# Graph attention layer followed by a quantised gated feed-forward block

A Trainium2 kernel in raw Bass, and a series of changes to it. Each change is traced through the code, then its result is given.

The kernel normalises 384 rows of 1,024 features and streams 56 weight chunks through `stage`, the first 52 of them on through `ring`. ACT rounds each chunk to its high part, GPSIMD or the vector engine takes the low remainder, and PE runs three matmul passes per product, with `w_high`, `w_low` and `w_used` ordering the slots. Three edge lists come back from DRAM as `tables` and are copied over `mask_flat`; for each head pair, PE fills score banks, the vector engine adds the mask, ACT takes exponentials, and the turned probabilities weigh the values. A quantised gate, up and down block follows, whose left output columns are computed directly by rows and whose right columns are computed transposed and turned back. Counting semaphores order every hand-over between engines, and the eight PSUM banks are reused under those counts.

## The inputs

The reference program's inputs, by name, type and shape:

~~~text
x: float32 [384, 1024]
src: int32 [6528]
dst: int32 [6528]
edge_type_5: int32 [6528]
L0_gnn_edge_type_weights: float32 [4]
L0_gnn_wq: float32 [1024, 1024]
L0_gnn_bq: float32 [1024]
L0_gnn_wk: float32 [1024, 1024]
L0_gnn_bk: float32 [1024]
L0_gnn_wv: float32 [1024, 1024]
L0_gnn_bv: float32 [1024]
L0_gnn_wiq: float32 [1024, 1024]
L0_gnn_biq: float32 [1024]
L0_gnn_wik: float32 [1024, 1024]
L0_gnn_bik: float32 [1024]
L0_gnn_wiv: float32 [1024, 1024]
L0_gnn_biv: float32 [1024]
L0_gnn_wo: float32 [1024, 1024]
L0_gnn_bo: float32 [1024]
L0_ffn_clip_x: float32 [1]
L0_ffn_clip_down: float32 [1]
L0_ffn_w_gate: float32 [352, 1024]
L0_ffn_w_up: float32 [352, 1024]
L0_ffn_w_down: float32 [1024, 352]
~~~

## The kernel

This version passes the check below. Parts that the changes do not touch are left out, as marked.

~~~python
from contextlib import ExitStack
import concourse.bass as bass
from concourse import mybir
F32 = mybir.dt.float32
F32R = mybir.dt.float32r
BF16 = mybir.dt.bfloat16
F16 = mybir.dt.float16
I32 = mybir.dt.int32
I8 = mybir.dt.int8
ALU = mybir.AluOpType
ACT = mybir.ActivationFunctionType
X_AXIS = mybir.AxisListType.X
AXES = (X_AXIS, mybir.AxisListType.XY)
P = 128
N = 384
NT = N // P
C = 1024
KT = C // P
D = 64
HC = C // 2
E = 6528
EC = 56
GROUPS = 13
LISTS = 3
PER_LIST = E // P // LISTS
I_F = 352
I_TILES = [(0, P), (P, P), (2 * P, I_F - 2 * P)]
IT = len(I_TILES)
RING = 4
STAGE = 4
PIECES = [slice(q * C // 4, (q + 1) * C // 4) for q in range(4)]
CV, CIV, CQ, CK, CPAIR, CO = 0, 8, 16, 24, 32, 48
CHUNKS = 56
BACK = 31
AHEAD = 2
TURNED_BACK = (4, 5, 6, 7)
MAGIC = 1.5 * 2.0 ** 23
HALF = 1536.0
HALF_BITS = 0x6600
NO_EDGE = -1e30
LEAST_WEIGHT = 1e-30
QMAX = 127.0
LN_EPS = 1e-5
ROOT_C = 32.0
SCALE = 1.0 / D ** 0.5
BIAS_V, BIAS_Q, BIAS_K, BIAS_IQ, BIAS_IK, BIAS_IV = (KT * i for i in range(6))
def gnn_ffn(nc, x, weights, biases, bias_o, edge_cols, edge_rows, edge_w, clips,
            w_gate_up, w_down, codes, out):
    with ExitStack() as ctx:
        def sb(name, shape, dt):
            return ctx.enter_context(nc.sbuf_tensor(name, shape, dt))
        def sem(name):
            return ctx.enter_context(nc.semaphore(name))
        X = sb("X", [P, NT, C], F32)
        XT = [sb(f"XT{i}", [P, KT, N], F32R) for i in range(2)]
        AT = [sb(f"AT{i}", [P, KT, N], F32R) for i in range(2)]
        QT = [sb(f"QT{i}", [P, KT, N], F32R) for i in range(2)]
        V2 = sb("V2", [P, NT, C], F32)
        stage = sb("stage", [P, STAGE, C], F32)
        ring = [sb(f"ring{i}", [P, RING, C], F32R) for i in range(2)]
        scratch = sb("scratch", [P, 3 * NT * N], F32)
        PT = [[sb(f"PT{h}{i}", [P, NT, N], F32R) for i in range(2)] for h in range(2)]
        Q2 = [[sb(f"Q2{b}{i}", [P, N], F32R) for i in range(2)] for b in range(2)]
        K2 = [sb(f"K2{i}", [P, N], F32R) for i in range(2)]
        ROWS = [slice(h * D, h * D + D) for h in range(2)]
        VA = [sb(f"VA{h}", [P, NT, P], F32R) for h in range(2)]
        guT = sb("guT", [P, KT, 2 * I_F], BF16)
        wdN = sb("wdN", [P, KT, I_F], BF16)
        ident = sb("ident", [P, P], F32)
        wide = sb("wide", [P, 5 * P], BF16)
# ... lines 71 to 73 left out
        bounds = sb("bounds", [P, 4], F32)
        bias = sb("bias", [P, 6 * KT], F32)
        edges = sb("edges", [P, 3, EC], I32)
        erow = sb("erow", [2 * EC, P], I32)
        rows = sb("rows", [2 * EC, P], F16)
        sel = sb("sel", [2 * EC, EC], F16)
        later = sb("later", [P, 8, P], BF16)
        turner = sb("turner", [P, P], F16)
        minus = sb("minus", [P, 1], F32)
        eps = sb("eps", [P, 1], F32)
        unclip = sb("unclip", [P, 1], F32)
        scaled_inv = sb("scaled_inv", [P, NT], F32)
        fsc = sb("fsc", [P, 3, 2 * 4, 2], F32)
# ... lines 87 to 101 left out
        PS = ctx.enter_context(nc.psum_tensor("PS", [P, 8, HC], F32))
        PROJ, TPOSE, OUT = 0, 2, 1
        def score_bank(p, h, m):
            return 2 + h * NT + m if p < 7 else 2 + (2 * m + h) % 4
        def turn_bank(p, h, m):
            return 2 + h * NT + m if p < 7 else 2 + (h * NT + m) % 4
        INNER_V = ((7, 6, 5), (0, 1, 4))
        KEYS = 4
# ... lines 110 to 113 left out
        FFN_BUF = (2, 0, 1, 2, 0, 1, 0, 1)
        FFN_LANDED = (32, 32, 32, 48, 64, 64, 96, 80)
        SM = [scratch[:, h * NT * N:(h + 1) * NT * N].rearrange("p (t n) -> p t n", t=NT) for h in range(2)]
# ... lines 117 to 136 left out
        DN_BANK = (6, 2, 0)
        wdT = stage[:, 2:4, :].rearrange("p s c -> p (s c)").bitcast(BF16)[:, 0:IT * C].rearrange("p (i c) -> p i c", i=IT)
        def dn_ps(i):
            return PS[:, DN_BANK[i], :].bitcast(BF16)
        WO, GATE, UP, DOWN, RED = ((0, 6), (7, 4), (5, (2, 4))), (2, 5, 1), (0, 7, 3), ((6, 2, 3, 4), (0, 5, 1, 7)), (5, 4)
        DIRECT, SPREAD = (5, 1, 7), 2
        TURNED = ((1, 0, 7), (3, 6, 4))
        V_BANK = (7, 6, 0, 1, 0, 1, 0, 1)
        FIRST = (4, 5, 6, 0, 1, 2, 3, 7)
        def x_turned(k):
            return PS[:, k, 0:N].rearrange("p (m n) -> p m n", m=NT) if k < 7 else PS[:, 4:4 + NT, N:HC]
        xt_tile = [[XT[i][:, k, :].rearrange("p (m n) -> p m n", m=NT) for k in range(KT)] for i in range(2)]
        def wo_chunk(c):
            if c < RING:
                return [ring[i][:, c, :] for i in range(2)]
            area, at_c = (QT, (c - RING) * C) if c < 7 else (AT, 0)
            return [area[i][:, :, :].rearrange("p k n -> p (k n)")[:, at_c:at_c + C] for i in range(2)]
        def turned(hf, m):
            return PS[:, TURNED[hf][m], :].rearrange("p (k n) -> p k n", k=4)
# ... lines 156 to 168 left out
        var_ready = sem("var_ready")
        root_ready = sem("root_ready")
        y_ready = sem("y_ready")
        t_full = sem("t_full")
        t_high = sem("t_high")
        t_low = sem("t_low")
        proj_high = sem("proj_high")
        proj_low = sem("proj_low")
        acc_free = sem("acc_free")
        rows_ready = sem("rows_ready")
        cols_ready = sem("cols_ready")
        blank_ready = sem("blank_ready")
        kind_ready = sem("kind_ready")
# ... lines 182 to 208 left out
        o_low = sem("o_low")
        soft_in = sem("soft_in")
        red_t = sem("red_t")
        red_b = sem("red_b")
        wo_full = sem("wo_full")
        mean_ready = sem("mean_ready")
        inv_ready = sem("inv_ready")
        centred = sem("centred")
        x_scaled = sem("x_scaled")
        t_ready = sem("t_ready")
        y_scaled = sem("y_scaled")
        xq_ready = sem("xq_ready")
        yt_full = sem("yt_full")
# ... lines 222 to 239 left out
        class Chain:
            def __init__(self, eng, s):
                self.eng, self.sem, self.n = eng, s, 0
            def link(self, ins):
                ins.then_inc(self.sem, 1)
                self.n = self.n + 1
            def join(self):
                self.eng.wait_ge(self.sem, self.n)
            def step(self, ins):
                self.link(ins)
                self.join()
        block = ctx.enter_context(nc.Block())
        @block.sync
        def _(sp):
            def load(c, slot):
                sp.dma_start(stage[:, slot, :], weights[bass.ds(c, 1), :, :].rearrange("c p n -> p (c n)")
                             ).then_inc(stage_in[slot], 16)
            def load_ffn(s, taken):
                if taken:
                    sp.wait_ge(ffn_evac, taken)
                i, j = s // 4, s % 4
                buf = FFN_BUF[s]
                if j < IT:
                    sp.dma_start(gu_in[buf], w_gate_up[IT * i + j:IT * i + j + 1, :, :].rearrange(
                        "s p (b n) -> p (s b) n", b=2)).then_inc(ffn_in[buf], 16)
                sp.dma_start(dn_in[buf], w_down[s:s + 1, :, :].rearrange("s p n -> p (s n)")
                             ).then_inc(ffn_in[buf], 16)
            for t in range(NT):
                sp.dma_start(X[:, t, :], x[t * P:(t + 1) * P, :]).then_inc(x_in[t], 16)
            for c in range(STAGE):
                load(c, c)
            sp.wait_ge(blank_ready, 1)
            for b in range(LISTS):
                sp.dma_start(codes[b].rearrange("(m p n) -> p m n", m=NT, p=P), blank.to_broadcast([P, NT, N])
                             ).then_inc(codes_blank[b], 16)
            def chunks(first, last):
                with sp.Fori(first // STAGE, last // STAGE) as i:
                    for j in range(STAGE):
                        sp.wait_ge(w_low, STAGE * i + (j - STAGE + 1))
                        load(STAGE * i + j, j)
            def next_chunk(c):
                sp.wait_ge(w_low, c - STAGE + 1)
                load(c, c % STAGE)
            sp.wait_ge(t_full, KT)
            load_ffn(0, 0)
            load_ffn(1, 0)
            next_chunk(4)
            load_ffn(2, 0)
            next_chunk(5)
            for c in range(6, 10):
                next_chunk(c)
            for c in range(10, 13):
                next_chunk(c)
            load_ffn(3, 1)
            next_chunk(13)
            load_ffn(4, 2)
            load_ffn(5, 3)
            next_chunk(14)
            next_chunk(15)
            load_ffn(6, 4)
            next_chunk(16)
            load_ffn(7, 5)
            for c in range(17, 20):
                next_chunk(c)
            chunks(20, CHUNKS)
            for m in range(NT):
                sp.wait_ge(row_out, m + 1)
                sp.dma_start(out[m * P:(m + 1) * P, 0:HC], X[:, m, 0:HC]).then_inc(out_done, 16)
            sp.wait_ge(out_done, 16 * (NT + 2))
        @block.gpsimd
        def _(pool):
            pool.memset(ident[:, :], 0.0).then_inc(consts, 1)
            pool.memset(wide[:, :], 0.0).then_inc(consts, 1)
            pool.memset(tri[:, :], 1.0).then_inc(consts, 1)
            pool.memset(minus[:, :], -HALF).then_inc(consts, 1)
# ... lines 315 to 330 left out
            pool.affine_select(out=turner[:, :], in_=turner[:, :], compare_op=ALU.not_equal, fill=1.0,
                               base=0, pattern=[[-1, P]], channel_multiplier=1).then_inc(consts, 1)
            pool.memset(blank, 0.0).then_inc(blank_ready, 1)
            chain = Chain(pool, pool_chain)
            chain.step(pool.affine_select(out=sel[:, :], in_=sel[:, :], compare_op=ALU.not_equal, fill=float(N),
# ... lines 336 to 338 left out
            SRC, DST, KEY, TYP, NEG, VAL, SPARE = range(7)
# ... lines 340 to 359 left out
            def low(c, slot):
                pool.wait_ge(w_high, c + 1)
                for piece in PIECES:
                    ins = pool.tensor_tensor(ring[1][:, slot, piece], stage[:, slot % STAGE, piece],
                                             ring[0][:, slot, piece].bitcast(F32), ALU.subtract)
                ins.then_inc(w_low, 1)
            pool.wait_ge(y_ready, NT + 1)
            for c in range(CIV + 1):
                low(c, c % RING)
            edge_values()
            low(CIV + 1, (CIV + 1) % RING)
            pool.wait_ge(place_ready, 1)
            for i in range(PER_LIST):
# ... lines 373 to 392 left out
            def spare_low(c):
                pool.wait_ge(w_high, c + 1)
                high, low_part = wo_chunk(c - CO)
                pool.tensor_tensor(low_part, stage[:, c % STAGE, :], high.bitcast(F32), ALU.subtract).then_inc(w_low, 1)
            def pair_v(u):
                for h, r in enumerate(ROWS):
                    if u:
                        pool.wait_ge(o_full, 2 * u + h - 1)
                    pool.tensor_copy(VA[h][:, :, r], V2[:, :, u * P + h * D:u * P + h * D + D]).then_inc(vp_high, 1)
                    pool.wait_ge(vp_high, 2 * u + h + 1)
                    pool.sem_inc(vp_seen, 1)
                    pool.tensor_tensor(VA[h][:, :, ROWS[1 - h]], V2[:, :, u * P + h * D:u * P + h * D + D],
                                       VA[h][:, :, r].bitcast(F32), ALU.subtract).then_inc(vp_low, 1)
            pair_v(0)
            for c in range(CPAIR + 4, 40):
# ... lines 408 to 413 left out
            low(50, 2)
            low(51, 3)
            spare_low(52)
            pair_v(7)
            for c in range(53, CHUNKS):
                spare_low(c)
            for m in range(NT):
                pool.wait_ge(row_scaled, m + 1)
                pool.tensor_tensor(X[:, m, 0:HC], row_part[m], X[:, m, 0:HC], ALU.add).then_inc(row_out, 1)
        @block.scalar
        def _(act):
            chain = Chain(act, act_chain)
            act.dma_start(edges[:, :, :], edge_cols).then_inc(edges_in, 16)
            act.dma_start(erow[:, :], edge_rows).then_inc(edges_in, 16)
            act.dma_start(bias[:, :], biases).then_inc(small_in, 16)
            act.dma_start(ew[:, 0, :], edge_w.rearrange("(a n) -> a n", a=1).to_broadcast([P, 4])
                          ).then_inc(small_in, 16)
# ... lines 431 to 434 left out
            def high(c2, c, slot):
                act.wait_ge(stage_in[slot % STAGE], 16 * (c2 + 1))
                act.wait_ge(w_used, c + 1)
                act.activation(ring[0][:, slot, :], stage[:, slot % STAGE, :], ACT.Copy).then_inc(w_high, 1)
            def spare_high(c):
                act.wait_ge(stage_in[c % STAGE], 16 * (c // STAGE + 1))
                act.wait_ge(w_used, RING + (CO if c == CHUNKS - 1 else CO - 1))
                act.activation(wo_chunk(c - CO)[0], stage[:, c % STAGE, :], ACT.Copy).then_inc(w_high, 1)
            def t_take(tau, bank, dst):
                act.wait_ge(t_full, tau + 1)
                act.activation(dst, PS[:, bank, 0:N], ACT.Copy).then_inc(t_high, 1)
            def root(var, m):
                act.activation(rs[:, 1, m:m + 1], var, ACT.Sqrt, scale=0.25, bias=eps[:, 0:1]).then_inc(root_ready, 1)
            act.wait_ge(var_ready, 1)
            root(mv[:, 0, 1:2], 0)
            act.wait_ge(x_in[1], 16)
# ... lines 451 to 484 left out
            for s in range(8):
# ... lines 486 to 496 left out
                act.activation(AT[0][:, s, :], PS[:, V_BANK[s], 0:N], ACT.Identity,
                               bias=bias[:, BIAS_V + s:BIAS_V + s + 1]).then_inc(proj_high, 1)
            for s in range(8):
                high((s + CIV + AHEAD) // STAGE, s + CIV + AHEAD, (s + AHEAD) % RING)
# ... lines 501 to 514 left out
            def q_high(t):
                act.wait_ge(w_used, 2 * t + (RING + CPAIR + 1))
                act.activation(Q2[t % 2][0][:, :], PS[:, PROJ, 0:N], ACT.Identity,
                               bias=bias[:, BIAS_IQ + t:BIAS_IQ + t + 1]).then_inc(proj_high, 1)
            def k_high(t):
                act.wait_ge(w_used, 2 * t + (RING + CPAIR + 2))
                act.activation(K2[0][:, :], PS[:, PROJ + (t < 2), 0:N], ACT.Identity,
                               bias=bias[:, BIAS_IK + t:BIAS_IK + t + 1]).then_inc(proj_high, 1)
            def exps(p, h):
                act.wait_ge(greatest_in, 2 * p + h + 1)
                for m in range(NT):
                    ins = act.activation(SM[h][:, m, :], SM[h][:, m, :], ACT.Exp, scale=-1.0,
                                         bias=smx[:, 0, h * NT + m:h * NT + m + 1],
                                         accum_out=smx[:, 2, h * NT + m:h * NT + m + 1])
                ins.then_inc(exp_done, 1)
            def o_take(u, h):
                r = slice(h * D, h * D + D)
                act.wait_ge(o_full, 2 * u + h + 1)
                act.activation(XT[0][r, u, :], PS[r, OUT, 0:N], ACT.Identity,
                               bias=bias[r, BIAS_IV + u:BIAS_IV + u + 1]).then_inc(o_high, 1)
            def probs_high(u, h):
                for m in range(NT):
                    t_take(6 * u + (KT + h * NT + m), turn_bank(u, h, m), PT[h][0][:, m, :])
            def pair_high(c):
                high(c // STAGE, c, c % RING)
# ... lines 540 to 616 left out
            def down_take(i):
                iw = I_TILES[i][1]
                act.wait_ge(down_full, i + 1)
                act.activation(wdT[0:iw, i, :], dn_ps(i)[0:iw, :], ACT.Copy).then_inc(down_ready, 1)
# ... lines 621 to 636 left out
        def _(pe):
            pe.sem_inc(w_used, RING)
            pe.wait_ge(consts, 11)
            def keep_clock(n, columns=slice(0, N), bank=0):
                for _ in range(n):
                    pe.matmul(PS[:, bank, columns], wide[:, 0:P], wide[:, 0:columns.stop - columns.start],
                              start=True, stop=True)
# ... lines 644 to 655 left out
            def passes(outs, lhs, rhs, start, stop):
                for n, (a, b) in enumerate(((0, 0), (0, 1), (1, 0))):
                    ins = pe.matmul(outs, lhs[a], rhs[b], start=start and n == 0, stop=stop and n == 2,
                                    skip_group_check=True)
                return ins
            def begin(c, a):
                pe.wait_ge(w_low, c + 1)
                if a is not None:
                    pe.wait_ge(proj_low, a + 1)
# ... lines 665 to 670 left out
            def finish(ins):
                ins.then_inc(w_used, 1)
            def project(c, a, slot, src):
                begin(c, a)
                finish(part(slot, slot % 2, src, range(KT)))
# ... lines 676 to 700 left out
                def rest(n):
                    k = FIRST[n]
                    if s == 0:
                        pe.wait_ge(t_low, 2 + n + 1)
                    pe.matmul(outs, w[0][:, k, :], XT[1][:, k, :], start=False, stop=False, skip_group_check=True)
                def low_weight(n):
                    k = FIRST[n]
                    return pe.matmul(outs, w[1][:, k, :], XT[0][:, k, :], start=False, stop=n == KT - 1,
                                     skip_group_check=True)
# ... lines 710 to 737 left out
            for c in range(8):
                i, j = c // 4, c % 4
                pe.wait_ge(w_low, CIV + c + 1)
                if i == 0:
                    pe.wait_ge(proj_low, 2 * j + 4)
                w = [ring[s][:, c % RING, :].rearrange("p (k o) -> p k o", k=2) for s in range(2)]
                for m in range(NT):
                    if c == 0 and m == 2:
                        pe.wait_ge(key_used, 13)
                    if c == 4 and m == 0:
                        pe.wait_ge(proj_low, 8 + 2)
                    for k2 in range(2):
                        k = 2 * j + k2
# ... lines 751 to 762 left out
            with pe.Fori(0, 2) as i:
                for j in range(4):
                    project(4 * i + (CK + j), 4 * i + (16 + j), j, XT)
            def score(p, tiles):
                for m in tiles:
                    for n, (a, b) in enumerate(((0, 0), (0, 1), (1, 0))):
                        for h, r in enumerate(ROWS):
                            ins = pe.matmul(PS[:, score_bank(p, h, m), 0:N], Q2[p % 2][a][r, m * P:(m + 1) * P],
                                            K2[b][r, :], start=n == 0, stop=n == 2)
                            if n == 2:
                                ins.then_inc(s_full[h], 1)
            def turn_probs(u, h):
                pe.wait_ge(p_ready, 2 * u + h + 1)
                for m in range(NT):
                    if u == 7 and (h, m) > (1, 0):
                        pe.wait_ge(t_low, 2 + KT + 6 * u + m)
                    for n in range(NT):
                        ins = pe.transpose(PS[:, turn_bank(u, h, m), n * P:(n + 1) * P],
                                           SM[h][:, n, m * P:(m + 1) * P], ident[:, :])
                    ins.then_inc(t_full, 1)
# ... lines 783 to 792 left out
            def pair_part(c, ks, bank=0):
                return part(c % RING, bank, QT if c % 2 == 0 else AT, ks)
            def pair_project(c, bank=0):
                finish(pair_part(c, range(KT), bank))
            project(32, 24, 0, QT)
            project(33, 25, 1, AT)
            begin(34, 26)
            pair_part(34, range(0, 6))
            pe.wait_ge(proj_low, 2 + 26)
            score(0, range(NT))
            finish(pair_part(34, range(6, 8)))
            begin(35, 27)
            pair_project(35, 1)
            turn_probs(0, 0)
            turn_probs(0, 1)
            begin(36, 28)
            pair_project(36)
            pe.wait_ge(proj_low, 2 + 28)
            weigh(0, 0)
            for u in range(5):
                pe.wait_ge(proj_low, 2 + 2 * u + 28)
                pe.wait_ge(t_low, 2 + KT + 6 * u + 6)
                score(u + 1, range(NT))
# ... lines 816 to 878 left out
            def turn_y(m, hf):
                pe.wait_ge(y_scaled, m + 1 if m < NT - 1 else NT + hf)
                for k in range(4):
                    kc = 4 * hf + k
                    ins = pe.transpose(turned(hf, m)[:, k, :], V2[:, m, kc * P:(kc + 1) * P], ident[:, :])
                ins.then_inc(yt_full, 1)
            def spread_max(n, at_col, turns):
                pe.wait_ge(red_t, turns)
                pe.transpose(PS[:, RED[n], 0:P], gmx[:, at_col:at_col + 1].to_broadcast([P, P]), ident[:, :]
                             ).then_inc(red_b, 1)
# ... lines 889 to 897 left out
            turn_y(1, 0)
            turn_y(1, 1)
            pe.wait_ge(x_added, 2 * NT)
            keep_clock(12, red_columns, RED[0])
            spread_max(0, 2, NT)
            turn_y(2, 0)
            pe.wait_ge(scale_ready, 1)
            keep_clock(2, red_columns, WO[2][1][0])
            turn_y(2, 1)
            def gate_up(g, i, ks, ms=slice(0, N)):
                i0, iw = I_TILES[i]
                for k in ks:
                    ins = pe.matmul(PS[0:iw, (GATE, UP)[g][i], ms], guT[:, k, g * I_F + i0:g * I_F + i0 + iw],
                                    xqT[:, k, ms], start=(k == 0 and ms.start == 0), stop=(k == KT - 1 and ms.stop == N),
                                    skip_group_check=True)
                return ins
            tile_columns = [slice(m * P, (m + 1) * P) for m in range(NT)]
            low_half, high_half = range(4), range(4, KT)
            for part in range(2):
                pe.wait_ge(xq_ready, part + 1)
                for i in range(IT):
                    if i == 2:
                        pe.wait_ge(t_ready, 2)
                    gate_up(0, i, low_half[2 * part:2 * part + 2], tile_columns[0])
            for i in range(2):
                pe.wait_ge(t_ready, i + 3)
                gate_up(1, i, low_half, tile_columns[0])
            pe.wait_ge(xq_ready, 3)
            for i in range(IT):
                gate_up(0, i, low_half, tile_columns[1])
            pe.wait_ge(t_ready, 5)
            gate_up(1, 2, low_half, tile_columns[0])
            for i in range(IT):
                gate_up(1, i, low_half, tile_columns[1])
            pe.wait_ge(xq_ready, 4)
            for g in range(2):
                for i in range(IT):
                    gate_up(g, i, low_half, tile_columns[2])
            for m in range(NT):
                pe.wait_ge(xq_ready, m + 5)
                ins = gate_up(0, 0, high_half, tile_columns[m])
            ins.then_inc(gu_full, 1)
            for i in range(IT):
                for g in range(2):
                    if (g, i) != (0, 0):
                        gate_up(g, i, high_half).then_inc(gu_full, 1)
            for i, (i0, iw) in enumerate(I_TILES):
                if i == 1:
                    pe.wait_ge(sig_ready, 1)
                if i == 2:
                    pe.wait_ge(up_seen, 1)
                for s in range(KT):
                    ins = pe.transpose(dn_ps(i)[0:iw, s * P:(s + 1) * P], wdN[:, s, i0:i0 + iw], wide[:, 2 * P:3 * P])
# ... lines 951 to 954 left out
            def down_in(i):
                pe.wait_ge(down_ready, max(i + 1, 2))
                pe.wait_ge(hq_ready, i + 1)
            def direct(m, i):
                iw = I_TILES[i][1]
                ins = pe.matmul(PS[:, DIRECT[m], :], hq[0:iw, i, m * P:(m + 1) * P], wdT[0:iw, i, 0:HC],
                                start=(i == 0), stop=(i == IT - 1), skip_group_check=True)
                if i == IT - 1:
                    ins.then_inc(row_full, 1)
            def down(n):
                j = TURNED_BACK[n]
                for i, (_, iw) in enumerate(I_TILES):
                    ins = pe.matmul(PS[:, DOWN[0][n], 0:N], wdT[0:iw, i, j * P:(j + 1) * P], hq[0:iw, i, :],
                                    start=(i == 0), stop=(i == IT - 1), skip_group_check=True)
                ins.then_inc(d_full, 1)
            def turn_back(n):
                pe.wait_ge(d_scaled, n + 1)
                if n:
                    pe.wait_ge(row_scaled, n)
                for m in range(NT):
                    ins = pe.transpose(PS[:, DOWN[1][n], m * P:(m + 1) * P], down_t[n][:, m * P:(m + 1) * P], ident[:, :])
                ins.then_inc(back_full, 1)
            for i in range(IT):
                down_in(i)
                for m in range(NT):
                    direct(m, i)
            down(0)
            down(1)
            down(2)
            turn_back(0)
            down(3)
            for n in range(1, 4):
                turn_back(n)
        @block.vector
        def _(dve):
            chain = Chain(dve, dve_chain)
            dve.sem_inc(t_low, 2)
            dve.sem_inc(proj_low, 2)
            def root_first(var, m):
                chain.link(dve.tensor_scalar(rs[:, 0, m:m + 1], var, LN_EPS, 0.25, ALU.add, ALU.mult))
            def root_turn(n, m):
                dve.wait_ge(root_ready, n)
                chain.link(dve.reciprocal(rs[:, 4, m:m + 1], rs[:, 1, m:m + 1]))
            def root_next(m):
                chain.link(dve.scalar_tensor_tensor(rs[:, 3, m:m + 1], rs[:, 4, m:m + 1], rs[:, 0, m:m + 1],
                                                    rs[:, 1, m:m + 1], ALU.mult, ALU.add))
            def root_last(m):
                chain.link(dve.reciprocal(rs[:, 2, m:m + 1], rs[:, 3, m:m + 1]))
            def norm(m, cs=slice(0, C)):
                dve.tensor_scalar(V2[:, m, cs], X[:, m, cs], mv[:, m, 0:1], rs[:, 2, m:m + 1],
                                  ALU.subtract, ALU.mult).then_inc(y_ready, 1)
            dve.wait_ge(x_in[0], 16)
            for g in range(2):
                chain.link(dve.bn_stats(stats[:, 0, g, :], X[:, 0, g * HC:(g + 1) * HC]))
            chain.join()
            dve.bn_aggr(mv[:, 0, :], stats[:, 0, :, :].rearrange("p a b -> p (a b)")).then_inc(var_ready, 1)
            dve.wait_ge(var_ready, 1)
            root_first(mv[:, 0, 1:2], 0)
            root_turn(1, 0)
# ... lines 1014 to 1043 left out
            def t_rest(tau, bank, high, low):
                dve.wait_ge(t_high, tau + 1)
                dve.tensor_tensor(low, PS[:, bank, 0:N], high.bitcast(F32), ALU.subtract).then_inc(t_low, 1)
# ... lines 1047 to 1049 left out
            SRC, DST, KEY, TYP, NEG, VAL = range(6)
            def tile_low(a, k, b, dst, col):
                dve.wait_ge(proj_high, a + 1)
                at_k = [dst[s][:, bass.ds(k, 1), :].rearrange("p k n -> p (k n)") for s in range(2)]
                dve.scalar_tensor_tensor(at_k[1], PS[:, PROJ + b, 0:N], bias[:, bass.ds(col, 1)],
                                         at_k[0].bitcast(F32), ALU.add, ALU.subtract).then_inc(proj_low, 1)
# ... lines 1056 to 1083 left out
            def low(c):
                dve.wait_ge(w_high, c + 1)
                dve.tensor_tensor(ring[1][:, c % RING, :], stage[:, c % STAGE, :], ring[0][:, c % RING, :].bitcast(F32),
                                  ALU.subtract).then_inc(w_low, 1)
            def kind_weights():
                dve.wait_ge(soft_in, 1)
                chain.step(dve.scalar_tensor_tensor(ew[:, 4, :], ew[:, 0, :], 0.0, ew[:, 3, :], ALU.max, ALU.add))
                dve.tensor_scalar(ew[:, 5, :], ew[:, 4, :], 1.0 / SCALE, LEAST_WEIGHT, ALU.mult, ALU.max
                                  ).then_inc(kind_ready, 1)
# ... lines 1093 to 1113 left out
            for s in range(8):
                low(CQ + 2 + s)
                if s < 2 * NT:
                    m, cs = s // 2, slice(s % 2 * HC, (s % 2 + 1) * HC)
                    dve.tensor_tensor(X[:, m, cs], X[:, m, cs], bo_bc[:, cs], ALU.add).then_inc(bo_added, 1)
                tile_low(s + 8, s, s % 2, QT, s + BIAS_Q)
            dve.wait_ge(soft_in, 2)
# ... lines 1121 to 1123 left out
            chain.step(dve.tensor_scalar(clip[:, 2, :], clip[:, 3, :], 1.0 / QMAX, None, ALU.mult))
            def k_tile(s):
                if CK + 2 + s < BACK:
                    low(CK + 2 + s)
                tile_low(s + 16, s, s % 2, AT, s + BIAS_K)
            def edge_base():
                for b in range(LISTS):
                    dve.wait_ge(codes_blank[b], 16)
                dve.wait_ge(kind_ready, 1)
                chain.link(dve.tensor_scalar(diag[:, :], ident[:, :], 0.0, NO_EDGE, ALU.is_equal, ALU.mult))
                chain.step(dve.memset(mask_flat, NO_EDGE))
                for m in range(NT):
                    chain.link(dve.scalar_tensor_tensor(mask[:, m, m * P:(m + 1) * P], ident[:, :], ew[:, 5, 3:4],
                                                        diag[:, :], ALU.mult, ALU.add))
                chain.join()
            def edges_over(b):
                dve.wait_ge(code_back[b], 16)
                chain.step(dve.copy_predicated(mask_flat, tables[b].bitcast(I32), tables[b]))
            for s in range(5):
                k_tile(s)
                if s == 1:
                    edge_base()
            edges_over(0)
            k_tile(5)
            edges_over(1)
            k_tile(6)
            edges_over(2)
            k_tile(7)
            def q_low(t):
                dve.wait_ge(proj_high, 2 * t + 25)
                dve.scalar_tensor_tensor(Q2[t % 2][1][:, :], PS[:, PROJ, 0:N], bias[:, BIAS_IQ + t:BIAS_IQ + t + 1],
                                         Q2[t % 2][0][:, :].bitcast(F32), ALU.add, ALU.subtract).then_inc(proj_low, 1)
            def k_low(t):
                dve.wait_ge(proj_high, 2 * t + 26)
                dve.scalar_tensor_tensor(K2[1][:, :], PS[:, PROJ + (t < 2), 0:N], bias[:, BIAS_IK + t:BIAS_IK + t + 1],
                                         K2[0][:, :].bitcast(F32), ALU.add, ALU.subtract).then_inc(proj_low, 1)
            def masked(p, h, tiles):
                for m in tiles:
                    dve.wait_ge(s_full[h], NT * p + m + 1)
                    dve.sem_inc(s_seen, 1)
                    ins = dve.tensor_tensor_reduce(SM[h][:, m, :], PS[:, score_bank(p, h, m), 0:N], mask[:, m, :],
                                                   -SCALE, 3e38, ALU.add, ALU.min,
                                                   smx[:, 0, h * NT + m:h * NT + m + 1])
                    if (p, m) == (7, 0):
                        ins.then_inc(s_free, 1)
                    if m == NT - 1:
                        ins.then_inc(greatest_in, 1)
# ... lines 1171 to 1183 left out
                dve.tensor_tensor(XT[1][r, u, :], PS[ROWS[1 - h], OUT, 0:N], XT[1][r, u, :].bitcast(F32), ALU.add
                                  ).then_inc(o_low, 1)
            def probs_low(u, h):
                for m in range(NT):
                    t_rest(6 * u + (KT + h * NT + m), turn_bank(u, h, m), PT[h][0][:, m, :], PT[h][1][:, m, :])
            q_low(0)
            k_low(0)
            masked(0, 0, range(NT))
            masked(0, 1, range(NT))
            normalise(0, 0)
            q_low(1)
            normalise(0, 1)
            k_low(1)
# ... lines 1197 to 1223 left out
            def greatest(n):
                dve.wait_ge(red_b, n + 1)
                chain.step(dve.tensor_reduce(gmx[:, 9 + n:10 + n], PS[:, RED[n], 0:P], X_AXIS, ALU.max))
                return dve.reciprocal(gmx[:, 11 + n:12 + n], gmx[:, 9 + n:10 + n])
            most, least, over, under = (smx[:, c, :] for c in range(4))
            for m in range(NT):
# ... lines 1230 to 1237 left out
                for n, cs, acc in parts:
# ... lines 1239 to 1241 left out
                    dve.wait_ge(wo_full, t + 1)
                    dve.sem_inc(s_seen, 1)
                    dve.tensor_tensor_reduce(X[:, m, cs], acc, X[:, m, cs], 1.0, -3e38,
                                             ALU.add, ALU.max, to).then_inc(x_added, 1)
                    dve.wait_ge(x_added, t + 1)
                    chain.link(dve.bn_stats(last_stats[:, n, :] if m == NT - 1 else stats[:, m, n, :], X[:, m, cs]))
                    if t == 2 * NT:
                        chain.join()
                        dve.bn_aggr(mv[:, m, :], last_stats[:, :, :].rearrange("p a b -> p (a b)")).then_inc(var_ready, 1)
                    chain.link(dve.tensor_reduce(low_to, X[:, m, cs], X_AXIS, ALU.min))
                    if t == 2 * NT - 1:
                        chain.join()
                        chain.link(dve.tensor_tensor(most[:, t:t + 1], most[:, t - 1:t], to, ALU.max))
                        chain.link(dve.tensor_tensor(least[:, t:t + 1], least[:, t - 1:t], low_to, ALU.min))
                chain.join()
                if m < NT - 1:
                    dve.bn_aggr(mv[:, m, :], stats[:, m, :, :].rearrange("p a b -> p (a b)")).then_inc(var_ready, 1)
                dve.wait_ge(var_ready, 2 + m + 1)
                if m < NT - 1:
                    dve.tensor_scalar(nmean[:, m:m + 1], mean, -1.0, None, ALU.mult).then_inc(mean_ready, 1)
                root_first(mv[:, m, 1:2], m)
                t = 2 * m
                high_two, low_two = ((most[:, t:t + 1], least[:, t:t + 1]) if m < NT - 1 else
                                     (bounds[:, 0:1], bounds[:, 1:2]))
                chain.link(dve.tensor_scalar(over[:, m:m + 1], high_two, most[:, t + 1:t + 2], mean,
                                             ALU.max, ALU.subtract))
                chain.link(dve.tensor_scalar(under[:, m:m + 1], low_two, least[:, t + 1:t + 2], mean,
                                             ALU.min, ALU.subtract))
                root_turn(NT + m + 1, m)
                chain.join()
                chain.link(dve.scalar_tensor_tensor(over[:, m:m + 1], under[:, m:m + 1], -1.0, over[:, m:m + 1],
                                                    ALU.mult, ALU.max))
                root_next(m)
                chain.join()
                root_last(m)
                chain.join()
                inv = rs[:, 2, m:m + 1]
                if m:
                    dve.wait_ge(red_t, m)
                    dve.scalar_tensor_tensor(gmx[:, m:m + 1], over[:, m:m + 1], inv, gmx[:, m - 1:m],
                                             ALU.mult, ALU.max).then_inc(red_t, 1)
                else:
                    dve.tensor_tensor(gmx[:, m:m + 1], over[:, m:m + 1], inv, ALU.mult).then_inc(red_t, 1)
                dve.tensor_scalar(scaled_inv[:, m:m + 1], inv, unclip[:, 0:1], None, ALU.mult).then_inc(inv_ready, 1)
            def last_y(hf):
                cs = slice(hf * HC, (hf + 1) * HC)
                dve.tensor_scalar(V2[:, NT - 1, cs], X[:, NT - 1, cs], mv[:, NT - 1, 0:1], scaled_inv[:, NT - 1:NT],
                                  ALU.subtract, ALU.mult).then_inc(y_scaled, 1)
            dve.wait_ge(inv_ready, NT)
            dve.wait_ge(y_scaled, NT - 1)
# ... lines 1292 to 1294 left out
            def widen(src, dst):
                return dve.tensor_copy(dst, src)
            for part in range(2):
                ks = slice(2 * part, 2 * part + 2)
                dve.wait_ge(t_ready, part + 1)
                widen(unit_q[0][:, ks, :], xqT[:, ks, 0:P]).then_inc(xq_ready, 1)
            for u in range(1, 2 * NT):
                hf, m = u // NT, u % NT
                dve.wait_ge(t_ready, u + 2)
                widen(unit_q[u], xqT[:, 4 * hf:4 * hf + 4, m * P:(m + 1) * P]).then_inc(xq_ready, 1)
                if u == NT:
                    dve.wait_ge(x_scaled, 1)
                    dve.tensor_scalar(wsc[:, :, :], fsc[:, 1, :, 0].rearrange("p (g i) -> p g i", g=2), gmx[:, 9:10],
                                      clip[:, 2, 0:1], ALU.mult, ALU.mult).then_inc(scales_ready, 1)
            for i, (_, iw) in enumerate(I_TILES):
                sg, ht = sig[0:iw, i, :], hid[0:iw, i, :]
                dve.wait_ge(sig_ready, i + 1)
                dve.wait_ge(gu_full, 2 * i + 2)
                dve.scalar_tensor_tensor(ht, PS[0:iw, UP[i], 0:N], wsc[0:iw, 1, i:i + 1], sg,
                                         ALU.mult, ALU.mult).then_inc(up_seen, 1)
                dve.wait_ge(up_seen, i + 1)
                chain.link(dve.tensor_reduce(gmx[0:iw, 4 + i:5 + i], ht, X_AXIS, ALU.max, apply_absolute_value=True))
                if i == 1:
                    chain.join()
                    chain.link(dve.tensor_scalar(gmx[:, 7:8], gmx[:, 4:5], gmx[:, 5:6], clip[:, 2, 1:2], ALU.max, ALU.mult))
            chain.join()
            dve.scalar_tensor_tensor(gmx[:, 8:9], gmx[:, 6:7], clip[:, 2, 1:2], gmx[:, 7:8], ALU.mult, ALU.max
                                     ).then_inc(red_t, 1)
            greatest(1).then_inc(h_scale, 1)
            dve.tensor_scalar(dsc[:, :], fsc[:, 1, :, 1], gmx[:, 10:11], None, ALU.mult).then_inc(dsc_ready, 1)
            dve.wait_ge(h_scale, 1)
            chain.step(dve.tensor_scalar(hid_q[0], hid[:, 0, :], gmx[:, 12:13], None, ALU.mult))
            widen(hid_q[0], hq[:, 0, :]).then_inc(hq_ready, 1)
            for i, (_, iw) in enumerate(I_TILES[1:], 1):
                dve.wait_ge(ht_ready, i)
                widen(hid_q[i][0:iw, :], hq[0:iw, i, :]).then_inc(hq_ready, 1)
            dve.wait_ge(scale_ready, 1)
            for m in range(NT):
                dve.wait_ge(row_full, m + 1)
                dve.scalar_tensor_tensor(row_part[m], PS[:, DIRECT[m], :], gmx[:, 10:11], row_scale, ALU.mult, ALU.mult
                                         ).then_inc(row_scaled, 1)
            for n, j in enumerate(TURNED_BACK):
                cs = slice(j * P, (j + 1) * P)
                dve.wait_ge(back_full, n + 1)
                dve.tensor_tensor(X[:, :, cs], PS[:, DOWN[1][n], 0:N].rearrange("p (m n) -> p m n", m=NT), X[:, :, cs],
                                  ALU.add).then_inc(y_out, 1)
NAMES = ["x", "weights", "biases", "bias_o", "edge_cols", "edge_rows", "edge_w", "clips",
         "w_gate_up", "w_down"]
# ... lines 1343 to 1346 left out
    def tiles(w):
        return np.asarray(w).reshape(KT, P, KT, P).transpose(0, 3, 2, 1).reshape(KT, P, C)
    def halves(w):
        return np.asarray(w).reshape(2, HC, 4, 2, P).transpose(0, 2, 4, 3, 1).reshape(8, P, C)
# ... lines 1351 to 1369 left out
def kernel(**inputs):
# ... lines 1371 to 1375 left out
    args = [nc.dram_tensor(f"in_{n}", arrays[f"in_{n}"].shape, mybir.dt.from_np(arrays[f"in_{n}"].dtype),
                           kind="ExternalInput").ap() for n in NAMES]
    out = nc.dram_tensor("out", (N, C), F32, kind="ExternalOutput").ap()
    codes = [nc.dram_tensor(f"codes{b}", (N * N,), F32, kind="Internal").ap() for b in range(LISTS)]
# ... lines 1380 to 1383 left out
~~~

## The check

Each version is built for the chip and then run in the instruction-level simulator with its race detector on. The run must end, and the outputs must be finite and agree with the reference within bounds. A version can fail by a data race (a PSUM bank conflict among them), a semaphore race, a deadlock, NaN or inf, wrong values, a read of memory that it has not written, or a refusal by the build. The simulator fills memory that was never written with NaN and refuses most reads of bytes that still belong to an earlier tile.

## Change 1, to the kernel above

~~~diff
--- before.py
+++ after.py
@@ -140,6 +140,7 @@
             return PS[:, DN_BANK[i], :].bitcast(BF16)
         WO, GATE, UP, DOWN, RED = ((0, 6), (7, 4), (5, (2, 4))), (2, 5, 1), (0, 7, 3), ((6, 2, 3, 4), (0, 5, 1, 7)), (5, 4)
         DIRECT, SPREAD = (5, 1, 7), 2
+        ROW_PIECES = (slice(0, HC // 2), slice(HC // 2, HC))
         TURNED = ((1, 0, 7), (3, 6, 4))
         V_BANK = (7, 6, 0, 1, 0, 1, 0, 1)
         FIRST = (4, 5, 6, 0, 1, 2, 3, 7)
@@ -303,9 +304,10 @@
                 next_chunk(c)
             chunks(20, CHUNKS)
             for m in range(NT):
-                sp.wait_ge(row_out, m + 1)
-                sp.dma_start(out[m * P:(m + 1) * P, 0:HC], X[:, m, 0:HC]).then_inc(out_done, 16)
-            sp.wait_ge(out_done, 16 * (NT + 2))
+                for n, cs in enumerate(ROW_PIECES):
+                    sp.wait_ge(row_out, 2 * m + n + 1)
+                    sp.dma_start(out[m * P:(m + 1) * P, cs], X[:, m, cs]).then_inc(out_done, 16)
+            sp.wait_ge(out_done, 16 * (2 * NT + 2))
         @block.gpsimd
         def _(pool):
             pool.memset(ident[:, :], 0.0).then_inc(consts, 1)
@@ -419,7 +421,8 @@
                 spare_low(c)
             for m in range(NT):
                 pool.wait_ge(row_scaled, m + 1)
-                pool.tensor_tensor(X[:, m, 0:HC], row_part[m], X[:, m, 0:HC], ALU.add).then_inc(row_out, 1)
+                for cs in ROW_PIECES:
+                    pool.tensor_tensor(X[:, m, cs], row_part[m][:, cs], X[:, m, cs], ALU.add).then_inc(row_out, 1)
         @block.scalar
         def _(act):
             chain = Chain(act, act_chain)
@@ -976,15 +979,15 @@
                 ins.then_inc(back_full, 1)
             for i in range(IT):
                 down_in(i)
-                for m in range(NT):
+                for m in range(2):
                     direct(m, i)
             down(0)
-            down(1)
-            down(2)
-            turn_back(0)
-            down(3)
-            for n in range(1, 4):
+            for i in range(IT):
+                direct(2, i)
+            for n in range(3):
+                down(n + 1)
                 turn_back(n)
+            turn_back(3)
         @block.vector
         def _(dve):
             chain = Chain(dve, dve_chain)
@@ -1139,16 +1142,13 @@
             def edges_over(b):
                 dve.wait_ge(code_back[b], 16)
                 chain.step(dve.copy_predicated(mask_flat, tables[b].bitcast(I32), tables[b]))
-            for s in range(5):
+            for s in range(7):
                 k_tile(s)
                 if s == 1:
                     edge_base()
             edges_over(0)
-            k_tile(5)
+            k_tile(7)
             edges_over(1)
-            k_tile(6)
-            edges_over(2)
-            k_tile(7)
             def q_low(t):
                 dve.wait_ge(proj_high, 2 * t + 25)
                 dve.scalar_tensor_tensor(Q2[t % 2][1][:, :], PS[:, PROJ, 0:N], bias[:, BIAS_IQ + t:BIAS_IQ + t + 1],
@@ -1245,9 +1245,6 @@
                                              ALU.add, ALU.max, to).then_inc(x_added, 1)
                     dve.wait_ge(x_added, t + 1)
                     chain.link(dve.bn_stats(last_stats[:, n, :] if m == NT - 1 else stats[:, m, n, :], X[:, m, cs]))
-                    if t == 2 * NT:
-                        chain.join()
-                        dve.bn_aggr(mv[:, m, :], last_stats[:, :, :].rearrange("p a b -> p (a b)")).then_inc(var_ready, 1)
                     chain.link(dve.tensor_reduce(low_to, X[:, m, cs], X_AXIS, ALU.min))
                     if t == 2 * NT - 1:
                         chain.join()
~~~

The change splits output rows into `ROW_PIECES`, reorders `direct`, `down` and `turn_back`, moves the `edges_over` calls and drops the one for list 2, and removes the `bn_aggr` at `t == 2 * NT`. Two things are to be checked: whether `mask_flat` receives all `LISTS` tables before `masked` reads it, and whether `mv` and `var_ready` are supplied for the last row tile.

`edges_over(b)` pairs `dve.wait_ge(code_back[b], 16)` with the predicated copy of `tables[b]` into `mask_flat`. `LISTS` is 3. The new sequence calls it for 0 and 1, and the call for 2 is deleted together with its wait. In the kernel above that wait stood before `masked(0, 0, range(NT))` on the vector engine. From there `greatest_in`, `exps`, `turn_probs` and `t_full` carried it to ACT's `probs_high` copies into `PT`.

Now that path carries `code_back[0]` and `code_back[1]` only. The DMA that fills `tables[2]` ends on `code_back[2]`, and the attention stage starts without having waited for it. The lines that place `tables` are left out; where `PT` takes over a table's memory, the transfer's write and ACT's copy are unordered, which is a data race. The mask also lacks the third list.

For the last row tile, `if m < NT - 1` skips the other `bn_aggr`. The first two tiles bring `var_ready` to 4, while `dve.wait_ge(var_ready, 2 + m + 1)` asks for 5. That wait would never end, but it stands after all attention, so the race is met first.

Verdict: it fails with a data race.

Result: the version failed with a data race.

~~~text
RaceCondition: Single-core race (core 0)
WRITE(PT00) without proper synchronization with prior op WRITE(PT00) that updates code_back2 to 16, but this WRITE only waited on code_back2 >= 0. The prior op is SDMA packets on SWDGE queue 0 (qPoolDynamic) engines 0,1,2,3,4,5,6,7,8,9,10,11,12,13,14,15 (#53 on engine 0).
Prior Instruction I-496 :  PL DMACopy wait:S[scattered2]>=272 out=[dt.float32@PT00_set:[[1152, 128], [384, 3], [1, 384]]] in=[dt.float32@codes2_set:[[384, 128], [49152, 3], [1, 384]]] queue=qPoolDynamic mode=Copy oob_is_err=True cce_op=AluOpType.bypass single_packet=False ant_dge_precooked=False  update:S[code_back2]+=16
[cut]
~~~

## Change 2, to the kernel above

~~~diff
--- before.py
+++ after.py
@@ -140,6 +140,7 @@
             return PS[:, DN_BANK[i], :].bitcast(BF16)
         WO, GATE, UP, DOWN, RED = ((0, 6), (7, 4), (5, (2, 4))), (2, 5, 1), (0, 7, 3), ((6, 2, 3, 4), (0, 5, 1, 7)), (5, 4)
         DIRECT, SPREAD = (5, 1, 7), 2
+        UP_PIECES = ((slice(0, N),), (slice(0, N),), (slice(0, 2 * P), slice(2 * P, N)))
         TURNED = ((1, 0, 7), (3, 6, 4))
         V_BANK = (7, 6, 0, 1, 0, 1, 0, 1)
         FIRST = (4, 5, 6, 0, 1, 2, 3, 7)
@@ -212,6 +213,8 @@
         red_b = sem("red_b")
         wo_full = sem("wo_full")
         mean_ready = sem("mean_ready")
+        lowest_in = sem("lowest_in")
+        reach_in = sem("reach_in")
         inv_ready = sem("inv_ready")
         centred = sem("centred")
         x_scaled = sem("x_scaled")
@@ -417,6 +420,14 @@
             pair_v(7)
             for c in range(53, CHUNKS):
                 spare_low(c)
+            most, least, over, under = (smx[:, c, :] for c in range(4))
+            m, t = NT - 1, 2 * NT - 1
+            pool.wait_ge(var_ready, 2 + NT)
+            pool.tensor_scalar(over[:, m:m + 1], bounds[:, 0:1], most[:, t:t + 1], mv[:, m, 0:1],
+                               ALU.max, ALU.subtract).then_inc(reach_in, 1)
+            pool.wait_ge(lowest_in, 1)
+            pool.tensor_scalar(under[:, m:m + 1], bounds[:, 1:2], least[:, t:t + 1], mv[:, m, 0:1],
+                               ALU.min, ALU.subtract).then_inc(reach_in, 1)
             for m in range(NT):
                 pool.wait_ge(row_scaled, m + 1)
                 pool.tensor_tensor(X[:, m, 0:HC], row_part[m], X[:, m, 0:HC], ALU.add).then_inc(row_out, 1)
@@ -930,17 +941,18 @@
             for i in range(IT):
                 gate_up(1, i, low_half, tile_columns[1])
             pe.wait_ge(xq_ready, 4)
-            for g in range(2):
-                for i in range(IT):
-                    gate_up(g, i, low_half, tile_columns[2])
-            for m in range(NT):
-                pe.wait_ge(xq_ready, m + 5)
-                ins = gate_up(0, 0, high_half, tile_columns[m])
-            ins.then_inc(gu_full, 1)
             for i in range(IT):
                 for g in range(2):
-                    if (g, i) != (0, 0):
-                        gate_up(g, i, high_half).then_inc(gu_full, 1)
+                    gate_up(g, i, low_half, tile_columns[2])
+                if i == 0:
+                    for m in range(NT):
+                        pe.wait_ge(xq_ready, m + 5)
+                        ins = gate_up(0, 0, high_half, tile_columns[m])
+                    ins.then_inc(gu_full, 1)
+                else:
+                    gate_up(0, i, high_half).then_inc(gu_full, 1)
+                for ms in UP_PIECES[i]:
+                    gate_up(1, i, high_half, ms).then_inc(gu_full, 1)
             for i, (i0, iw) in enumerate(I_TILES):
                 if i == 1:
                     pe.wait_ge(sig_ready, 1)
@@ -1248,7 +1260,11 @@
                     if t == 2 * NT:
                         chain.join()
                         dve.bn_aggr(mv[:, m, :], last_stats[:, :, :].rearrange("p a b -> p (a b)")).then_inc(var_ready, 1)
-                    chain.link(dve.tensor_reduce(low_to, X[:, m, cs], X_AXIS, ALU.min))
+                    lowest = dve.tensor_reduce(low_to, X[:, m, cs], X_AXIS, ALU.min)
+                    if t == 2 * NT:
+                        lowest.then_inc(lowest_in, 1)
+                    else:
+                        chain.link(lowest)
                     if t == 2 * NT - 1:
                         chain.join()
                         chain.link(dve.tensor_tensor(most[:, t:t + 1], most[:, t - 1:t], to, ALU.max))
@@ -1261,17 +1277,20 @@
                     dve.tensor_scalar(nmean[:, m:m + 1], mean, -1.0, None, ALU.mult).then_inc(mean_ready, 1)
                 root_first(mv[:, m, 1:2], m)
                 t = 2 * m
-                high_two, low_two = ((most[:, t:t + 1], least[:, t:t + 1]) if m < NT - 1 else
-                                     (bounds[:, 0:1], bounds[:, 1:2]))
-                chain.link(dve.tensor_scalar(over[:, m:m + 1], high_two, most[:, t + 1:t + 2], mean,
-                                             ALU.max, ALU.subtract))
-                chain.link(dve.tensor_scalar(under[:, m:m + 1], low_two, least[:, t + 1:t + 2], mean,
-                                             ALU.min, ALU.subtract))
+                if m < NT - 1:
+                    chain.link(dve.tensor_scalar(over[:, m:m + 1], most[:, t:t + 1], most[:, t + 1:t + 2], mean,
+                                                 ALU.max, ALU.subtract))
+                    chain.link(dve.tensor_scalar(under[:, m:m + 1], least[:, t:t + 1], least[:, t + 1:t + 2], mean,
+                                                 ALU.min, ALU.subtract))
                 root_turn(NT + m + 1, m)
                 chain.join()
+                if m == NT - 1:
+                    root_next(m)
+                    dve.wait_ge(reach_in, 2)
                 chain.link(dve.scalar_tensor_tensor(over[:, m:m + 1], under[:, m:m + 1], -1.0, over[:, m:m + 1],
                                                     ALU.mult, ALU.max))
-                root_next(m)
+                if m < NT - 1:
+                    root_next(m)
                 chain.join()
                 root_last(m)
                 chain.join()
@@ -1309,14 +1328,15 @@
             for i, (_, iw) in enumerate(I_TILES):
                 sg, ht = sig[0:iw, i, :], hid[0:iw, i, :]
                 dve.wait_ge(sig_ready, i + 1)
-                dve.wait_ge(gu_full, 2 * i + 2)
-                dve.scalar_tensor_tensor(ht, PS[0:iw, UP[i], 0:N], wsc[0:iw, 1, i:i + 1], sg,
-                                         ALU.mult, ALU.mult).then_inc(up_seen, 1)
-                dve.wait_ge(up_seen, i + 1)
-                chain.link(dve.tensor_reduce(gmx[0:iw, 4 + i:5 + i], ht, X_AXIS, ALU.max, apply_absolute_value=True))
-                if i == 1:
+                for n, ms in enumerate(UP_PIECES[i]):
+                    dve.wait_ge(gu_full, 2 * i + 2 + n)
+                    dve.scalar_tensor_tensor(ht[:, ms], PS[0:iw, UP[i], ms], wsc[0:iw, 1, i:i + 1], sg[:, ms],
+                                             ALU.mult, ALU.mult).then_inc(up_seen, 1)
+                if i == 2:
                     chain.join()
                     chain.link(dve.tensor_scalar(gmx[:, 7:8], gmx[:, 4:5], gmx[:, 5:6], clip[:, 2, 1:2], ALU.max, ALU.mult))
+                dve.wait_ge(up_seen, i + len(UP_PIECES[i]))
+                chain.link(dve.tensor_reduce(gmx[0:iw, 4 + i:5 + i], ht, X_AXIS, ALU.max, apply_absolute_value=True))
             chain.join()
             dve.scalar_tensor_tensor(gmx[:, 8:9], gmx[:, 6:7], clip[:, 2, 1:2], gmx[:, 7:8], ALU.mult, ALU.max
                                      ).then_inc(red_t, 1)
~~~

The change moves the last tile's `over` and `under` to the GPSIMD engine, reorders the `gate_up` calls, and splits the last up product by `UP_PIECES`. Two things are to be checked: whether `var_ready`, `lowest_in` and `reach_in` order every cross-engine access to `bounds`, `most`, `least`, `over` and `under`, and whether `gu_full` makes reading one piece of bank `UP[2]` safe beside matmuls into the other.

In the last row tile `chain.join()` covers the chained writes of `most` and `least` before `bn_aggr` raises `var_ready` to 5, the value in `pool.wait_ge(var_ready, 2 + NT)`. The last `tensor_reduce` into `low_to` raises `lowest_in`, which Pool awaits before `under`. Both Pool results raise `reach_in`, and the vector engine waits for 2 before it combines `over` and `under`. This hand-over is ordered.

`UP[2]` is bank 3, and the last tile has 96 rows. `UP_PIECES[2]` names columns 0:256 and 256:384, bytes 0 to 1,023 and 1,024 to 1,535 of one 2,048-byte bank. `gu_full` reaches 4 after tiles 0 and 1, 5 after the last gate, 6 after the first piece and 7 after the second.

For `n = 0` the vector engine waits for 2 * 2 + 2 + 0 = 6 and reads `PS[0:iw, UP[i], ms]`. PE's four matmuls into 256:384 are still to come, in the same three quadrants. The Trainium skill's page "PSUM — Partial Sum Buffer" forbids two engines in one bank and quadrant at once, disjoint columns included. The read and those writes collide.

Verdict: it fails with a data race.

Result: the version failed with a data race.

~~~text
PsumBankConflict: PSUM bank conflict (core 0): DVE READ(PS) and the earlier PE WRITE(PS) both use PSUM bank 3, partitions 0-31, and nothing orders them: the earlier instruction is PE instruction #2009 and engine DVE is only synchronized with PE instructions through #2005. Two engines may not access one 2048-byte PSUM bank within the same 32-partition quadrant at the same time, reads included and whether or not their bytes overlap (here partitions 0-95 on PE and 0-95 on DVE): the bank is one single-ported RAM per partition and the hardware does not arbitrate. On trn2 the NEFF runs to completion and NRT reports TRAINIUM_NC_ERROR_TYPE_PSUM_COLLISION (NRT_EXEC_COMPLETED_WITH_ERR, code 1004), a colliding read can return corrupted data and a colliding Activation or DVE write is mostly dropped; measured for every pairing of a PE write, an Activation read or write and a DVE read or write in one block, clean across quadrants and across banks. Order the two with a semaphore wait, or put them on different banks. (neuron-cc's scheduler fences such pairs, in a pass concourse does not run; Tile serializes the accesses to each PSUM bank.)
[cut]
~~~

## Change 3, to the kernel above

This one passes the check and is taken as given; later changes start from it.

~~~diff
--- before.py
+++ after.py
@@ -140,6 +140,7 @@
             return PS[:, DN_BANK[i], :].bitcast(BF16)
         WO, GATE, UP, DOWN, RED = ((0, 6), (7, 4), (5, (2, 4))), (2, 5, 1), (0, 7, 3), ((6, 2, 3, 4), (0, 5, 1, 7)), (5, 4)
         DIRECT, SPREAD = (5, 1, 7), 2
+        ROW_PIECES = (slice(0, HC // 2), slice(HC // 2, HC))
         TURNED = ((1, 0, 7), (3, 6, 4))
         V_BANK = (7, 6, 0, 1, 0, 1, 0, 1)
         FIRST = (4, 5, 6, 0, 1, 2, 3, 7)
@@ -303,9 +304,10 @@
                 next_chunk(c)
             chunks(20, CHUNKS)
             for m in range(NT):
-                sp.wait_ge(row_out, m + 1)
-                sp.dma_start(out[m * P:(m + 1) * P, 0:HC], X[:, m, 0:HC]).then_inc(out_done, 16)
-            sp.wait_ge(out_done, 16 * (NT + 2))
+                for n, cs in enumerate(ROW_PIECES):
+                    sp.wait_ge(row_out, 2 * m + n + 1)
+                    sp.dma_start(out[m * P:(m + 1) * P, cs], X[:, m, cs]).then_inc(out_done, 16)
+            sp.wait_ge(out_done, 16 * (2 * NT + 2))
         @block.gpsimd
         def _(pool):
             pool.memset(ident[:, :], 0.0).then_inc(consts, 1)
@@ -419,7 +421,8 @@
                 spare_low(c)
             for m in range(NT):
                 pool.wait_ge(row_scaled, m + 1)
-                pool.tensor_tensor(X[:, m, 0:HC], row_part[m], X[:, m, 0:HC], ALU.add).then_inc(row_out, 1)
+                for cs in ROW_PIECES:
+                    pool.tensor_tensor(X[:, m, cs], row_part[m][:, cs], X[:, m, cs], ALU.add).then_inc(row_out, 1)
         @block.scalar
         def _(act):
             chain = Chain(act, act_chain)
@@ -976,15 +979,15 @@
                 ins.then_inc(back_full, 1)
             for i in range(IT):
                 down_in(i)
-                for m in range(NT):
+                for m in range(2):
                     direct(m, i)
             down(0)
-            down(1)
-            down(2)
-            turn_back(0)
-            down(3)
-            for n in range(1, 4):
+            for i in range(IT):
+                direct(2, i)
+            for n in range(3):
+                down(n + 1)
                 turn_back(n)
+            turn_back(3)
         @block.vector
         def _(dve):
             chain = Chain(dve, dve_chain)
@@ -1139,16 +1142,13 @@
             def edges_over(b):
                 dve.wait_ge(code_back[b], 16)
                 chain.step(dve.copy_predicated(mask_flat, tables[b].bitcast(I32), tables[b]))
-            for s in range(5):
+            for s in range(7):
                 k_tile(s)
                 if s == 1:
                     edge_base()
             edges_over(0)
-            k_tile(5)
+            k_tile(7)
             edges_over(1)
-            k_tile(6)
-            edges_over(2)
-            k_tile(7)
             def q_low(t):
                 dve.wait_ge(proj_high, 2 * t + 25)
                 dve.scalar_tensor_tensor(Q2[t % 2][1][:, :], PS[:, PROJ, 0:N], bias[:, BIAS_IQ + t:BIAS_IQ + t + 1],
@@ -1187,6 +1187,7 @@
                 for m in range(NT):
                     t_rest(6 * u + (KT + h * NT + m), turn_bank(u, h, m), PT[h][0][:, m, :], PT[h][1][:, m, :])
             q_low(0)
+            edges_over(2)
             k_low(0)
             masked(0, 0, range(NT))
             masked(0, 1, range(NT))
~~~

## Change 4, on top of change 3

~~~diff
--- before.py
+++ after.py
@@ -1142,13 +1142,16 @@
             def edges_over(b):
                 dve.wait_ge(code_back[b], 16)
                 chain.step(dve.copy_predicated(mask_flat, tables[b].bitcast(I32), tables[b]))
-            for s in range(7):
+            for s in range(5):
                 k_tile(s)
                 if s == 1:
                     edge_base()
             edges_over(0)
+            k_tile(5)
+            edges_over(1)
+            k_tile(6)
+            edges_over(2)
             k_tile(7)
-            edges_over(1)
             def q_low(t):
                 dve.wait_ge(proj_high, 2 * t + 25)
                 dve.scalar_tensor_tensor(Q2[t % 2][1][:, :], PS[:, PROJ, 0:N], bias[:, BIAS_IQ + t:BIAS_IQ + t + 1],
~~~

The change puts `edges_over(0)`, `edges_over(1)` and `edges_over(2)` back between the last `k_tile` calls, while the `edges_over(2)` after `q_low(0)` stays. Two things are to be checked: whether `tables[2]` still holds the third list when the later `edges_over(2)` reads it, and whether applying that list twice leaves `mask_flat` with the values that `masked` needs.

`tables[2]` is read between `k_tile(6)` and `k_tile(7)` and again after `q_low(0)`, the place where the version it starts from reads it. Before that second read the vector engine has raised the same `proj_low` increments in both versions, 27 with the initial 2. `score(0, range(NT))` needs 28, which `k_low(0)` raises afterwards, so the writes of `SM` and `PT` that follow the scores come later. Between the two reads the vector engine itself writes only `AT[1]` and `Q2[0][1]`, since 24 + 2 + 7 is not below `BACK`. No writer is released sooner, and the table still holds list 2.

`copy_predicated` stores a table's words where their bits are nonzero and leaves the rest of `mask_flat` alone. `edge_base()` runs at `s == 1`, then the lists come in the order 0, 1, 2, 2. Nothing writes `mask_flat` between the last two, so the same words land in the same places. `chain.step` completes each copy before `masked(0, 0, range(NT))`. The repeated wait finds `code_back[2]` already at 16 and passes.

Verdict: it passes the check.

Result: the version passed the check.
